# A change to a kernel

A Trainium2 kernel in raw Bass. Each change is traced through the code before it is run; then its result is given, and at the end why.

## The inputs

From the reference program:

~~~python
kernel_name = 'mk_recurrent_d1_jaxref_r4_ee35cf'
_drawn_inputs = setup_inputs
def setup_inputs(seed: int=0):
    np.random.seed(seed)
    _w = jnp.asarray
    def _L0_attn_setup():
        import jax, jax.numpy as jnp
        import numpy as np
        N_HEADS = 16
        ROPE_BASE = 10000.0
        def _rope(x):
            B, L, H, Dh = x.shape
            half = Dh // 2
            inv_freq = 1.0 / ROPE_BASE ** (jnp.arange(0, half, dtype=jnp.float32) / half)
            ang = jnp.arange(L, dtype=jnp.float32)[:, None] * inv_freq[None, :]
            cos = jnp.concatenate([jnp.cos(ang), jnp.cos(ang)], axis=-1).astype(x.dtype)
            sin = jnp.concatenate([jnp.sin(ang), jnp.sin(ang)], axis=-1).astype(x.dtype)
            cos = cos[None, :, None, :]
            sin = sin[None, :, None, :]
            x1, x2 = (x[..., :half], x[..., half:])
            rot = jnp.concatenate([-x2, x1], axis=-1)
            return x * cos + rot * sin
        key = jax.random.key(seed)
        k1, k2, k3 = jax.random.split(key, 3)
        B, L, D = (2, 512, 256)
        x = jax.random.normal(k1, (B, L, D), dtype=jnp.float32)
        w_qkv = jax.random.normal(k2, (3 * D, D), dtype=jnp.float32) * D ** (-0.5)
        w_out = jax.random.normal(k3, (D, D), dtype=jnp.float32) * D ** (-0.5)
        return {'x': x, 'w_qkv': w_qkv, 'w_out': w_out}
    _L0_attn_in = _L0_attn_setup()
    def _L0_ffn_setup():
        import jax, jax.numpy as jnp
        import numpy as np
        B, S, H, E, D = (4, 1024, 256, 8, 64)
        key = jax.random.key(seed)
        k0, k1, k2, k3, k4 = jax.random.split(key, 5)
        scale_h = 1.0 / np.sqrt(H)
        scale_d = 1.0 / np.sqrt(D)
        return {'x': jax.random.normal(k0, (B, S, H), dtype=jnp.float32), 'gate_w': jax.random.normal(k1, (E, H), dtype=jnp.float32) * scale_h, 'wg': jax.random.normal(k2, (E, H, D), dtype=jnp.float32) * scale_h, 'wu': jax.random.normal(k3, (E, H, D), dtype=jnp.float32) * scale_h, 'wd': jax.random.normal(k4, (E, D, H), dtype=jnp.float32) * scale_d}
    _L0_ffn_in = _L0_ffn_setup()
    _d = {'L0_attn_x': _L0_attn_in['x'], 'L0_attn_w_qkv': _L0_attn_in['w_qkv'], 'L0_attn_w_out': _L0_attn_in['w_out'], 'L0_ffn_gate_w': _L0_ffn_in['gate_w'], 'L0_ffn_wg': _L0_ffn_in['wg'], 'L0_ffn_wu': _L0_ffn_in['wu'], 'L0_ffn_wd': _L0_ffn_in['wd']}
    _x0 = _d['L0_attn_x']
    _d['L0_attn_x'] = jax.random.normal(jax.random.fold_in(jax.random.key(seed), 1), (2, 2048, 256), dtype=_x0.dtype)
    del _x0
    return _d
def setup_inputs(seed=0):
    import zlib
    import numpy as np
    out = dict(_drawn_inputs(seed))
    spreads = {}
    factors = {}
    for name, (base, spread) in spreads.items():
        noise = np.random.default_rng([zlib.crc32(name.encode()), seed]).standard_normal(out[name].shape)
        drawn = base * np.exp(spread * noise) if base else spread * noise
        out[name] = jnp.asarray(drawn.astype(out[name].dtype))
    for name, factor in factors.items():
        out[name] = (out[name] * factor).astype(out[name].dtype)
    return out
~~~

## The kernel

This version passes the check below. Parts that the changes do not touch are left out, as marked.

~~~python
import concourse.bass as bass
from concourse import mybir
from contextlib import ExitStack
def layer_kernel(nc, x_in, w_in, wout_in, wg_in, wu_in, wd_in, rope_in, ident_in, rank_in, out):
    F32, BF16, F32R = mybir.dt.float32, mybir.dt.bfloat16, mybir.dt.float32r
    ALU, ACT, AX = mybir.AluOpType, mybir.ActivationFunctionType, mybir.AxisListType
    B, L, D = 2, 2048, 256
    H, DH = 16, 16
    E, DE = 8, 64
    P = 128
    NT = B * L // P
    GT = 4
    NG = NT // GT
    W = GT * P
    KC = D // P
    KB = L // P
    XCUT = (0, GT, 2 * GT, 4 * GT, NT)
    LAG = 2
    EARLY = KB + 4
    NF = NT + E - 1
    ZR = 3
    FG = 3
    XR = 3
    SC = 14
    FB = 2
    QK = 2 * D
    VG = D + E
    NPART = 2
    KR = 3 * DH
    KS = KR + NPART
    ABASE = 64
    HM = 2 * KC
    NM = NPART * HM
    NH = B * H
    QT = L // W
    SCALE = DH ** -0.5
    EPS = 1e-5
    NC = B * KC
    NR = 4
    CP = NH // 2 // NC
    LOADS = 4
    CUTS = 4
    NBB = 3
    PVB = 3
    AB = 4
    AHEAD = KB + 5
    x_v = x_in.rearrange("b (t p) d -> p (b t) d", p=P)
    out_v = out.rearrange("b (t p) d -> p (b t) d", p=P)
    ctx = ExitStack()
    with ctx:
        def sb(name, shape, dt=F32):
            return ctx.enter_context(nc.sbuf_tensor(name, shape, dt))
        def sem(name):
            return ctx.enter_context(nc.semaphore(name))
        parts_d = nc.dram_tensor("parts_d", (NPART, 2, B * D, L), F32, kind="Internal").ap()
        onum_d = nc.dram_tensor("onum_d", (B * D, L), F32, kind="Internal").ap()
        orec_d = nc.dram_tensor("orec_d", (NH, L), F32, kind="Internal").ap()
        xs_d = nc.dram_tensor("xs_d", (NF * P, D), F32, kind="Internal").ap()
        ys_d = nc.dram_tensor("ys_d", (NF * P, D), F32, kind="Internal").ap()
        x_sb = sb("x_sb", [P, NT, D])
        v_sb = sb("v_sb", [P, NT, D])
        gate = sb("gate", [P, NT, D])
        rope = sb("rope", [P, NT, 3 * DH // 2])
        ident = sb("ident", [P, P])
        before_b = sb("before_b", [P, P], BF16)
        ones_b = sb("ones_b", [P, P], BF16)
        rank = sb("rank", [P, E])
        mean = sb("mean", [P, NT])
        rstd = sb("rstd", [P, NT])
        qs = [sb(f"qs{i}", [P, L]) for i in range(2)]
        ks = [sb(f"ks{i}", [P, L]) for i in range(2)]
        ARENA = 18800
        arena = sb("arena", [P, ARENA])
        at = [0]
        def cut(shape, dt=F32):
            n = 1
            for s in shape:
                n *= s
            words = n * (2 if dt == BF16 else 4) // 4
            flat = arena[:, at[0]:at[0] + words]
            at[0] += words
            assert at[0] <= ARENA
            if dt == BF16:
                flat = flat.bitcast(BF16)
            if len(shape) == 1:
                return flat
            names = "abcd"[:len(shape)]
            return flat.rearrange(f"p ({' '.join(names)}) -> p {' '.join(names)}", **dict(zip(names, shape)))
        w_sb = cut([KC, QK + VG])
        xnT = [cut([KC, W]) for _ in range(2)]
        qk_s = [cut([QK]) for _ in range(GT)]
        setup_at = at[0]
        stats = cut([NT, 6])
        tmp = cut([4, NT])
        at[0] = setup_at
        ra = [cut([QK]) for _ in range(2)]
        rb = [cut([QK]) for _ in range(2)]
        rq = [cut([QK]) for _ in range(2)]
        logits = cut([NT, E])
        GROUPS_END = at[0]
        at[0] = 0
        onum = cut([NC, L])
        orec = cut([L])
        HEADS_AT = at[0]
        assert HEADS_AT >= GROUPS_END
        at[0] = 0
# ... lines 107 to 116 left out
        at[0] = HEADS_AT
# ... lines 118 to 126 left out
        after_prob, at[0] = at[0], res_at
        res = [cut([2, D]) for _ in range(NR)]
        assert at[0] <= after_prob
        at[0] = after_prob
# ... lines 131 to 134 left out
        after_zeros, at[0] = at[0], zeros_at
# ... lines 136 to 143 left out
        at[0] = after_zeros
# ... lines 145 to 153 left out
        ps = ctx.enter_context(nc.psum_tensor("ps", [P, 8, 512], F32))
        def bank_b(i):
            return ps[:, i, :].bitcast(BF16)
        x_loaded = [sem(f"x_loaded{i}") for i in range(len(XCUT) - 1)]
        first_loaded = sem("first_loaded")
        weights_loaded = sem("weights_loaded")
        stats_done = sem("stats_done")
        dve_step = sem("dve_step")
        var_ready = sem("var_ready")
        std_ready = sem("std_ready")
        centered = sem("centered")
        xn_ready = sem("xn_ready")
        xt_done = sem("xt_done")
        xt_out = sem("xt_out")
        qkv_done = sem("qkv_done")
        qkv_out = sem("qkv_out")
        rotated = sem("rotated")
# ... lines 171 to 201 left out
        first_ones = sem("first_ones")
# ... lines 203 to 224 left out
        PSTORES = 16 * NPART * 2
        NW = 2
        NP = NH // 2
        BUSES = [[len(range((i - s) % NBB, KB * QT, NBB)) for i in range(NBB)] for s in range(2)]
        PAIR_BUSES = [BUSES[0][i] + BUSES[1][i] for i in range(NBB)]
        NB2 = KB // 2
        ENDT = KB // 2
        SETUP_STEPS = 14
        from_one = [*pv_done, *exp_done, *o_out, *o_stored, *a_reduced, *spread_in, *rec_stored]
        counters_set = sem("counters_set")
        def past(n):
            return n + 1
        def b_bank(s, kb, c):
            return (kb * QT + c + s) % NBB
        def b_before(pi, s, kb, c):
            bank = b_bank(s, kb, c)
            return pi * PAIR_BUSES[bank] + (s * BUSES[0][bank] + (kb * QT + c) // NBB)
        block = ctx.enter_context(nc.Block())
        def stack_loads(eng, head, qstack, kstack, base, done):
            rows = bass.ds(head * DH, DH)
            eng.dma_start(qstack[base:base + 2 * DH, :],
                          parts_d[0, 0, rows, :].unsqueeze(0).to_broadcast([2, DH, L])).then_inc(done, 16)
            eng.dma_start(qstack[base + 2 * DH:base + 3 * DH, :], parts_d[1, 0, rows, :]).then_inc(done, 16)
            eng.dma_start(kstack[base:base + 2 * DH, :], parts_d[:, 1, rows, :]).then_inc(done, 16)
            eng.dma_start(kstack[base + 2 * DH:base + 3 * DH, :], parts_d[0, 1, rows, :]).then_inc(done, 16)
        @block.sync
        def _(sp):
            for i, (lo, hi) in enumerate(zip(XCUT, XCUT[1:])):
                sp.dma_start(x_sb[:, lo:hi, :], x_v[:, lo:hi, :]).then_inc(x_loaded[i], 16)
            sp.wait_ge(counters_set, 1)
            def clear_rows(i):
                sp.wait_ge(pads_zeroed, 1)
                sp.dma_start(xs_d[i * ZR * P:(i + 1) * ZR * P, :].rearrange("(p z) d -> p z d", z=ZR),
                             zeros).then_inc(rows_zeroed, 16)
            for p in range(NT // 2):
                b, t = divmod(p, KB // 2)
                sp.wait_ge(pt_out, 2 * p + 2)
                for m in range(NPART * 2):
                    a, qk = divmod(m, 2)
                    sp.dma_start(parts_d[a, qk, b * D:(b + 1) * D, t * 2 * P:(t + 1) * 2 * P].rearrange(
                        "(c p) t -> p c t", p=P),
                        pst[p % 2][:, m * KC:(m + 1) * KC, :]).then_inc(parts_stored[p % 2], 16)
                if p == NT // 4 - 1:
                    for i in range(2):
                        sp.wait_ge(parts_stored[i], PSTORES * NT // 8)
                    sp.wait_ge(first_ones, 2)
                    stack_loads(sp, 0, qs[0], ks[0], ABASE, a_loaded[0])
                if p == NT // 4:
                    stack_loads(sp, 0, qs[0], ks[0], 0, loaded[0])
                if p == NT // 4 + 1:
                    stack_loads(sp, 1, qs[1], ks[1], ABASE, a_loaded[1])
                if p == NT // 4 + 2:
                    stack_loads(sp, 1, qs[1], ks[1], 0, loaded[1])
                if p < NF // ZR:
                    clear_rows(p)
            def load_a(head, s):
                stack_loads(sp, head, qs[s], ks[s], ABASE, a_loaded[s])
            def load(head, s):
                stack_loads(sp, head, qs[s], ks[s], 0, loaded[s])
            def shift(head, s):
                sp.wait_ge(mrow_ready, head + 1)
                for q in range(4):
                    sp.dma_start(qs[s][KR:KS, :].rearrange("a (t q i) -> a t q i", q=4, i=32)[:, :, q, :],
                                 mrow[32 * q:32 * (q + 1), :]).then_inc(shift_loaded[s], 16)
            def store_sums(head, s, pi):
                sp.wait_ge(o_out[s], past(pi + 1))
                sp.wait_ge(rec_stored[s], past(pi * 16))
                sp.dma_start(spread[s], osb[s][0:P:32, :]).then_inc(spread_in[s], 16)
                for c in range(QT):
                    sp.dma_start(onum_d[bass.ds(head * DH, DH), c * W:(c + 1) * W],
                                 osb[s][32 * c + 1:32 * c + 1 + DH, :]).then_inc(o_stored[s], 16)
            def store_inverse(head, s, pi):
                sp.wait_ge(rec_ready[s], pi + 1 + s)
                sp.dma_start(orec_d[bass.ds(head, 1), :].rearrange("h (c t) -> (h c) t", t=L // P),
                             spread[s]).then_inc(rec_stored[s], 16)
            def load_chunk(m, p0, p1):
                rows = slice(p0 * 2 * DH, p1 * 2 * DH)
                heads = slice((m * CP + p0) * 2, (m * CP + p1) * 2)
                if m:
                    sp.wait_ge(chunk_weighed, m)
                for s in range(2):
                    sp.wait_ge(o_stored[s], past(16 * QT * (m * CP + p1)))
                sp.dma_start(onum[rows, m, :], onum_d[m * P + rows.start:m * P + rows.stop, :]).then_inc(chunk_loaded, 16)
                for s in range(2):
                    sp.wait_ge(rec_stored[s], past(16 * (m * CP + p1)))
                src = orec_d[heads, :].unsqueeze(1).to_broadcast([(p1 - p0) * 2, DH, L])
                sp.dma_start(orec[rows, :], src).then_inc(chunk_loaded, 16)
            shift(0, 0)
            for i in range(2):
# ... lines 314 to 316 left out
            def load_sorted(g):
                if g >= XR:
                    sp.wait_ge(xs_turned, (g - XR + 1) * FG)
                sp.dma_start(xs[g % XR], xs_d[g * FG * P:(g + 1) * FG * P, :].rearrange(
                    "(z p) d -> p z d", p=P)).then_inc(xs_loaded[g % XR], 16)
            def store_sorted(g):
                sp.wait_ge(y_out, (g + 1) * FG)
                sp.dma_start(ys_d[g * FG * P:(g + 1) * FG * P, :].rearrange("(z p) d -> p z d", p=P),
                             ysb[g % XR]).then_inc(y_stored[g % XR], 16)
            def load_experts():
                sp.wait_ge(won_ready, 1)
                for k in range(KC):
                    for i, src in enumerate((wg_in, wu_in)):
                        sp.dma_start(wgu[:, k, :, i * DE:(i + 1) * DE],
                                     src[:, k, :].rearrange("p (e f) -> p e f", f=DE)).then_inc(expert_weights, 16)
                for i in range(2):
                    sp.dma_start(wd2[0:DE, :, :].rearrange("p (c i) d -> p c i d", i=2)[:, :, i, :],
                                 wd_in[i * DE:(i + 1) * DE, :, :]).then_inc(expert_weights, 16)
            def experts():
                sp.wait_ge(rows_sorted, 16 * NT)
                for g in range(XR):
                    load_sorted(g)
                for g in range(NF // FG):
                    if XR <= g + XR - 1 < NF // FG:
                        load_sorted(g + XR - 1)
                    store_sorted(g)
# ... lines 343 to 362 left out
            for m in range(NC):
# ... lines 364 to 366 left out
                if m == 0:
                    for i in range(XR):
                        sp.wait_ge(y_stored[i], 16 * len(range(i, NF // FG, XR)))
                if not peeled:
                    load_chunk(m, 0, CP)
# ... lines 372 to 376 left out
        def _(act):
            for dst, src in ((ident[:], ident_in), (w_sb, w_in)):
                act.dma_start(dst, src).then_inc(first_loaded, 16)
            for dst, src in ((rope[:], rope_in), (rank[:], rank_in)):
                act.dma_start(dst, src).then_inc(weights_loaded, 16)
            act.dma_start(wo_sb, wout_in).then_inc(wo_loaded, 16)
            act.wait_ge(counters_set, 1)
            act.wait_ge(var_ready, 1)
            nc.scalar.activation(tmp[:, 3, 0:GT], tmp[:, 2, 0:GT], ACT.Sqrt).then_inc(std_ready, 1)
            def xt_copy(n, i):
                act.wait_ge(xt_done, n * 2 + (i + 1))
                if n > 1:
                    act.wait_ge(qkv_done, (n - 1) * GT)
                nc.scalar.copy(xnT[n % 2][:, :, i * 2 * P:(i + 1) * 2 * P],
                               ps[:, 4, :].rearrange("p (k t) -> p k t", k=KC)).then_inc(xt_out, 1)
            def qkv_copy(t):
                o = 2 * (t % 2)
                act.wait_ge(qkv_done, t + 1)
                if t >= GT:
                    act.wait_ge(rotated, t - GT + 1)
                nc.scalar.copy(qk_s[t % GT], ps[:, o, :])
                nc.scalar.copy(v_sb[:, t:t + 1, :], ps[:, o + 1, 0:D].unsqueeze(1))
                nc.scalar.copy(logits[:, t, :], ps[:, o + 1, D:VG]).then_inc(qkv_out, 1)
            def high_part(t):
                p, half = divmod(t, 2)
                act.wait_ge(pt_done, t + 1)
                if p >= 2 and half == 0:
                    act.wait_ge(parts_stored[p % 2], p // 2 * PSTORES)
                nc.scalar.copy(pst[p % 2][:, 0:HM, half * P:(half + 1) * P].bitcast(F32R),
                               ps[:, 5, :].rearrange("p (m t) -> p m t", m=HM)).then_inc(hi_out, 1)
            xt_copy(0, 0)
            xt_copy(0, 1)
            act.wait_ge(var_ready, 2)
            nc.scalar.activation(tmp[:, 3, GT:NT], tmp[:, 2, GT:NT], ACT.Sqrt).then_inc(std_ready, 1)
            for t in range(NT):
                n, j = divmod(t, GT)
                qkv_copy(t)
                if j < 2 and n + 1 < NG:
                    xt_copy(n + 1, j)
                if t >= LAG:
                    high_part(t - LAG)
            for t in range(NT - LAG, NT):
                high_part(t)
            act.wait_ge(counts_done, 1)
            nc.scalar.copy(counts, ps[:, 0, 0:2 * E]).then_inc(counts_out, 1)
            for i in range(2):
                act.wait_ge(parts_stored[i], PSTORES * NT // 4)
            def turned_out(i):
                act.wait_ge(xs_turned, i + 1)
                nc.scalar.copy(xsT[i % 2], ps[:, AB, 0:D].rearrange("p (k t) -> p k t", k=KC)).then_inc(xs_out, 1)
            def experts():
                turned_out(0)
                for i in range(NF + 2):
                    if i < NF:
                        act.wait_ge(hid_done, i + 1)
                        if i >= 2:
                            act.wait_ge(inter_ready, i - 1)
                        nc.scalar.activation(hr[i % 2], ps[:, AB + 1, 0:DE], ACT.Relu).then_inc(relu_done, 1)
                    if i + 1 < NF:
                        turned_out(i + 1)
                    if i >= 2:
                        act.wait_ge(y_done, i - 1)
                        g, z = divmod(i - 2, FG)
                        if g >= XR and z == 0:
                            act.wait_ge(y_stored[g % XR], g // XR * 16)
                        nc.scalar.activation(ysb[g % XR][:, z, :], ps[:, AB + 3, 0:D], ACT.Silu).then_inc(y_out, 1)
                act.wait_ge(xs_out, NF)
                nc.scalar.activation(xsT[0][:, 0, 0:1], xsT[0][:, 0, 0:1], ACT.Exp)
            def sums_out(s, pi):
                act.wait_ge(pv_done[1], past(pi * KB + (s + 1) * NB2))
                act.wait_ge(spread_in[s], past(pi * 16))
                act.wait_ge(o_stored[s], past(pi * (16 * QT)))
                nc.scalar.copy(osb[s], ps[:, PVB, :]).then_inc(o_out[s], 1)
            def exps(pi, s, first):
                for kb in range(KB):
                    act.wait_ge(pv_done[kb % 2], past(pi * KB + (s * NB2 + kb // 2)))
                    for c in range(QT):
                        bank = b_bank(s, kb, c)
                        act.wait_ge(scored[bank], b_before(pi, s, kb, c) + 1)
                        nc.scalar.activation(prob[kb % 2][:, c * W:(c + 1) * W], ps[:, bank, :], ACT.Exp,
                                             scale=SCALE).then_inc(exp_done[bank], 1)
                        if kb == 0 and c == 2 and not first:
                            sums_out(1 - s, pi - 1 + s)
# ... lines 460 to 469 left out
            for b in range(B):
                for i in range(ENDT):
                    n = b * ENDT + i
                    act.wait_ge(res_ready[n % NR], n // NR + 1)
                    act.dma_start(out_v[:, 2 * n:2 * n + 2, :], res[n % NR]).then_inc(res_stored[n % NR], 16)
            for i in range(NR):
                act.wait_ge(res_stored[i], 16 * B * ENDT // NR)
        @block.vector
        def _(dve):
            base, count = [0], [0]
            def link(ins, wait=True):
                count[0] += 1
                ins.then_inc(dve_step, 1)
                if wait:
                    dve.wait_ge(dve_step, base[0] + count[0])
            def moments(k, pieces):
                ts = slice(XCUT[pieces[0]], XCUT[pieces[-1] + 1])
                for i in pieces:
                    dve.wait_ge(x_loaded[i], 16)
                    for t in range(XCUT[i], XCUT[i + 1]):
                        nc.vector.bn_stats(stats[:, t, :], x_sb[:, t, :]).then_inc(stats_done, 1)
                dve.wait_ge(stats_done, ts.stop)
                link(nc.vector.tensor_tensor(mean[:, ts], stats[:, ts, 1], stats[:, ts, 4], ALU.add))
                link(nc.vector.tensor_scalar(mean[:, ts], mean[:, ts], 0.5, None, ALU.mult))
                link(nc.vector.tensor_tensor(tmp[:, 0, ts], stats[:, ts, 1], stats[:, ts, 4], ALU.subtract))
                link(nc.vector.tensor_tensor(tmp[:, 0, ts], tmp[:, 0, ts], tmp[:, 0, ts], ALU.mult))
                link(nc.vector.tensor_tensor(tmp[:, 1, ts], stats[:, ts, 2], stats[:, ts, 5], ALU.add))
                link(nc.vector.tensor_scalar(tmp[:, 1, ts], tmp[:, 1, ts], 1.0 / D, EPS, ALU.mult, ALU.add))
                nc.vector.scalar_tensor_tensor(out=tmp[:, 2, ts], in0=tmp[:, 0, ts], scalar=0.25, in1=tmp[:, 1, ts],
                                               op0=ALU.mult, op1=ALU.add).then_inc(var_ready, 1)
                dve.wait_ge(std_ready, k + 1)
                link(nc.vector.reciprocal(rstd[:, ts], tmp[:, 3, ts]))
            dve.wait_ge(counters_set, 1)
            for i in range(2):
                nc.vector.memset(ks[i][32:64, :], -1.0).then_inc(first_ones, 1)
            dve.wait_ge(first_loaded, 16 * 2)
            moments(0, (0,))
            for j in range(GT):
                ins = nc.vector.tensor_scalar(gate[:, j, :], x_sb[:, j, :], mean[:, j:j + 1], rstd[:, j:j + 1],
                                              ALU.subtract, ALU.mult)
            ins.then_inc(xn_ready, 1)
            moments(1, (1, 2, 3))
            dve.wait_ge(weights_loaded, 16 * NW)
            def rotate(t):
                tab = rope[:, t:t + 1, :]
                hd = DH // 2
                dve.wait_ge(qkv_out, t + 1)
                q2 = qk_s[t % GT].rearrange("p (h d) -> p h d", d=hd)
                q4 = qk_s[t % GT].rearrange("p (h a d) -> p h a d", a=2, d=hd)
                u4 = ra[t % 2].rearrange("p (h d) -> p h d", d=hd)
                b4 = rb[t % 2].rearrange("p (h a d) -> p h a d", a=2, d=hd)
                if t >= 2:
                    dve.wait_ge(rope_done, t - 1)
                nc.vector.tensor_tensor(u4, q2, tab[:, :, 0:hd].to_broadcast([P, 2 * QK // DH, hd]), ALU.mult)
                nc.vector.tensor_tensor(b4[:, :, 0, :], q4[:, :, 1, :],
                                        tab[:, :, 2 * hd:3 * hd].to_broadcast([P, QK // DH, hd]), ALU.mult)
                nc.vector.tensor_tensor(b4[:, :, 1, :], q4[:, :, 0, :],
                                        tab[:, :, hd:2 * hd].to_broadcast([P, QK // DH, hd]), ALU.mult).then_inc(rotated, 1)
            def low_part(t):
                dve.wait_ge(hi_out, t + 1)
                p, half = divmod(t, 2)
                here = slice(half * P, (half + 1) * P)
                nc.vector.tensor_tensor(pst[p % 2][:, HM:NM, here].bitcast(F32R),
                                        ps[:, 5, :].rearrange("p (m t) -> p m t", m=HM),
                                        pst[p % 2][:, 0:HM, here], ALU.subtract).then_inc(pt_out, 1)
            def reduce_early(t, u):
                dve.wait_ge(a_scored[u], t + 1)
                nc.vector.tensor_reduce(most[0][:, t, u:u + 1], ps[:, 6:8, :], AX.XY, ALU.max).then_inc(a_reduced[u], 1)
            assert count[0] == SETUP_STEPS
            for t in range(NT):
                if t >= EARLY:
                    reduce_early(t - EARLY, 0)
                rotate(t)
                if t >= EARLY:
                    reduce_early(t - EARLY, 1)
                if t >= LAG:
                    low_part(t - LAG)
            for t in range(NT - LAG, NT):
                low_part(t)
            nc.vector.memset(spread[1], 1.0)
            def reduce(t, head_slot, tile, u):
                dve.wait_ge(a_scored[u], t + 1)
                nc.vector.tensor_reduce(most[head_slot][:, tile, u:u + 1], ps[:, AB + 2 * u:AB + 2 + 2 * u, :], AX.XY,
                                        ALU.max).then_inc(a_reduced[u], 1)
            def cut_maxima(k, head, head_slot, slot_before=None, uses=None):
                if k == 0:
                    for u in range(2):
                        dve.wait_ge(a_reduced[u], past(head * KB + KB))
                    link(nc.vector.tensor_reduce(best_m, most[head_slot], AX.X, ALU.max), wait=False)
                else:
                    dve.wait_ge(dve_step, base[0] + count[0])
                if k == 1:
                    link(nc.vector.tensor_copy(mpart[:, 0:KB].bitcast(F32R), best_m), wait=False)
# ... lines 563 to 569 left out
            routed = [0]
            def route(ins):
                routed[0] += 1
                ins.then_inc(route_step, 1)
                dve.wait_ge(route_step, routed[0])
            def choose():
                full = [P, NT, E]
                dve.wait_ge(rows_zeroed, 16 * (NF // ZR))
                route(nc.vector.tensor_reduce(best_l, logits, AX.X, ALU.max))
                route(nc.vector.tensor_tensor(hit, logits, best_l.unsqueeze(2).to_broadcast(full), ALU.is_equal))
                route(nc.vector.tensor_tensor(hit, hit, rank[:].unsqueeze(1).to_broadcast(full), ALU.mult))
                route(nc.vector.tensor_reduce(best_l, hit, AX.X, ALU.max))
                nc.vector.tensor_tensor(won, hit, best_l.unsqueeze(2).to_broadcast(full), ALU.is_equal).then_inc(won_ready, 1)
                nc.vector.memset(ends[0][:, 0:E], 0.0)
                route(nc.vector.memset(ends[1][:, 0:E], 0.0))
# ... lines 585 to 599 left out
                route(nc.vector.tensor_tensor(past_end, tile_no.unsqueeze(2).to_broadcast([P, NF, E]),
                                              end.unsqueeze(1).to_broadcast([P, NF, E]), ALU.is_ge))
                route(nc.vector.tensor_reduce(expert_f, past_end, AX.X, ALU.add))
                route(nc.vector.tensor_scalar(expert_f, expert_f, float(E - 1), None, ALU.min))
                nc.vector.tensor_copy(expert, expert_f).then_inc(expert_ready, 1)
            choose()
            for t in range(NT - EARLY, KB):
                for u in range(2):
                    reduce(t, 0, t, u)
            base[0], count[0] = SETUP_STEPS, 0
            for k in range(CUTS):
                cut_maxima(k, 0, 0)
            for t in range(KB, AHEAD):
# ... lines 613 to 615 left out
            def invert(s, n):
                dve.wait_ge(spread_in[s], past(n * 16))
                nc.vector.reciprocal(spread[s], spread[s]).then_inc(rec_ready[s], 1)
# ... lines 619 to 630 left out
            def pair(pi, last_pair):
                for s in range(2):
                    for kb in range(KB):
                        step(pi, last_pair, s, kb)
            def experts():
                for i in range(NF + 1):
                    if i < NF:
                        dve.wait_ge(relu_done, i + 1)
                        nc.vector.tensor_tensor(hu[i % 2], hr[i % 2], ps[:, AB + 1, DE:2 * DE], ALU.mult).then_inc(hu_ready, 1)
                        dve.wait_ge(hu_ready, i + 1)
                        if i == 0:
# ... lines 642 to 644 left out
                        nc.vector.tensor_tensor(inter[i % 2][:, 0:DE], hu[i % 2], hr[i % 2],
                                                ALU.mult).then_inc(inter_ready, 1)
                    if i >= 1:
                        dve.wait_ge(inter_turned, i)
# ... lines 649 to 665 left out
            for b in range(B):
                for i in range(ENDT):
                    n = b * ENDT + i
                    if n == ENDT - 2:
                        dve.wait_ge(chunk_loaded, 16 * 2 * (NC + 1))
                        for t in range(QT):
                            sl = onum[:, NC - 1, t * W:(t + 1) * W]
                            nc.vector.tensor_tensor(sl, sl, orec[:, t * W:(t + 1) * W], ALU.mult).then_inc(normed, 1)
                    if n == 0:
                        dve.wait_ge(gate_ready, 16 * NT)
# ... lines 676 to 683 left out
        def _(pool):
            for counter in from_one:
                pool.sem_inc(counter, 1)
            pool.sem_inc(counters_set, 1)
            def step(ins):
                done[0] += 1
                ins.then_inc(pool_step, 1)
                pool.wait_ge(pool_step, done[0])
            done = [0]
            TT = nc.gpsimd.tensor_tensor
# ... lines 694 to 697 left out
            nc.gpsimd.iota(tile_no, [[1, NF]], base=0, channel_multiplier=0, allow_small_or_imprecise_dtypes=True)
            for i in range(2):
                nc.gpsimd.memset(held[i][:, 0:KB, :], 0.0)
            for s in range(2):
                ins = nc.gpsimd.memset(vst[s], 1.0)
            ins.then_inc(consts_ready, 1)
            pool.wait_ge(dve_step, SETUP_STEPS)
            def normal(n):
                tiles = slice(n * GT, (n + 1) * GT)
                TT(gate[:, tiles, :], x_sb[:, tiles, :], mean[:, tiles].unsqueeze(2).to_broadcast([P, GT, D]),
                   ALU.subtract).then_inc(centered, 1)
                pool.wait_ge(centered, n)
                TT(gate[:, tiles, :], gate[:, tiles, :], rstd[:, tiles].unsqueeze(2).to_broadcast([P, GT, D]),
                   ALU.mult).then_inc(xn_ready, 1)
            def add_turned(t):
                pool.wait_ge(rotated, t + 1)
                if t >= 2:
                    pool.wait_ge(pt_done, t - 1)
                TT(rq[t % 2], ra[t % 2], rb[t % 2], ALU.add).then_inc(rope_done, 1)
            normal(1)
            normal(2)
            for t in range(NT):
                add_turned(t)
                n, j = divmod(t, GT)
                if j == 2 and n + 3 < NG:
                    normal(n + 3)
            def route():
                pool.wait_ge(won_ready, 1)
                d, i = 1, 0
                while d < NT:
                    if d == 1:
                        step(nc.gpsimd.tensor_copy(held[1][:, KB:, :], won))
                        i = 1
                    a, b = held[i], held[1 - i]
                    step(TT(b[:, KB:, :], a[:, KB:, :], a[:, KB - d:KB - d + NT, :], ALU.add))
                    i, d = 1 - i, 2 * d
                so_far = held[i]
                nc.gpsimd.tensor_copy(own_b, so_far[:, KB + NT - 1, :]).then_inc(own_ready, 1)
                return so_far
            def place(so_far):
                pool.wait_ge(off_ready, 1)
                full = [P, NT, E]
                step(TT(hit, so_far[:, KB:, :], off.unsqueeze(1).to_broadcast(full), ALU.add))
                step(TT(hit, hit, won, ALU.mult))
                for n in (4, 2):
                    step(TT(hit[:, :, 0:n], hit[:, :, 0:n], hit[:, :, n:2 * n], ALU.add))
                step(TT(pos_f.unsqueeze(2), hit[:, :, 0:1], hit[:, :, 1:2], ALU.add))
                step(nc.gpsimd.tensor_copy(pos, pos_f))
                pool.wait_ge(rows_zeroed, 16 * (NF // ZR))
                pool.wait_ge(xn_ready, NG)
            def scatter(lo, hi):
                for t in range(lo, hi):
                    if t:
                        pool.wait_ge(rows_sorted, 16 * t)
                    nc.gpsimd.indirect_dma_start(xs_d, bass.IndirectOffsetOnAxis(ap=pos[:, t:t + 1], axis=0),
                                                 gate[:, t, :], None).then_inc(rows_sorted, 16)
            def collect(lo, hi):
                if lo == 0:
                    for i in range(XR):
                        pool.wait_ge(y_stored[i], 16 * len(range(i, NF // FG, XR)))
                    pool.wait_ge(rows_sorted, 16 * NT)
                for t in range(lo, hi):
                    if t:
                        pool.wait_ge(gate_ready, 16 * t)
                    nc.gpsimd.indirect_dma_start(gate[:, t, :], None, ys_d,
                                                 bass.IndirectOffsetOnAxis(ap=pos[:, t:t + 1], axis=0)).then_inc(gate_ready, 16)
            def stage(b, j, s, pi):
                pool.wait_ge(o_out[s], past(pi))
                h = j * 2 + s
                pool.wait_ge(consts_ready, 1)
                nc.gpsimd.tensor_copy(vst[s][:, :, 1:1 + DH],
                                      v_sb[:, b * KB:(b + 1) * KB, bass.ds(h * DH, DH)]).then_inc(v_staged[s], 1)
            def weigh(m):
                pool.wait_ge(chunk_loaded, 16 * 2 * (m + 1))
                nc.gpsimd.tensor_tensor(onum[:, m, :], onum[:, m, :], orec, ALU.mult).then_inc(chunk_weighed, 1)
# ... lines 773 to 804 left out
        def _(pe):
            pe.wait_ge(counters_set, 1)
            pe.wait_ge(first_loaded, 16 * 2)
            def turn_x(n, i):
                pe.wait_ge(xn_ready, n + 1)
                if n or i:
                    pe.wait_ge(xt_out, n * 2 + i)
                for j in range(2 * i, 2 * i + 2):
                    for k in range(KC):
                        last = nc.tensor.transpose(ps[:, 4, (2 * k + j % 2) * P:(2 * k + j % 2 + 1) * P],
                                                   gate[:, n * GT + j, k * P:(k + 1) * P], ident[:])
                last.then_inc(xt_done, 1)
            def qkv(t):
# ... lines 818 to 828 left out
                last.then_inc(qkv_done, 1)
            def turn_q(t):
                pe.wait_ge(rope_done, t + 1)
                if t:
                    pe.wait_ge(pt_out, t)
                for q in range(HM):
                    last = nc.tensor.transpose(ps[:, 5, q * P:(q + 1) * P], rq[t % 2][:, q * P:(q + 1) * P], ident[:])
                last.then_inc(pt_done, 1)
            def score_early(t, u):
                if u:
                    pe.wait_ge(a_reduced[0], past(t + 1))
                elif t:
                    pe.wait_ge(a_reduced[1], past(t))
                else:
                    pe.wait_ge(a_loaded[0], 16 * LOADS)
                for h in range(2):
                    last = nc.tensor.matmul(ps[:, 6 + h, :], qs[0][ABASE:ABASE + KR, t * P:(t + 1) * P].bitcast(F32R),
                                            ks[0][ABASE:ABASE + KR, (2 * u + h) * W:(2 * u + h + 1) * W].bitcast(F32R),
                                            start=True, stop=True)
                last.then_inc(a_scored[u], 1)
# ... lines 849 to 855 left out
                if j < 2 and n + 1 < NG:
                    turn_x(n + 1, j)
                if t >= LAG:
                    turn_q(t - LAG)
                if t >= EARLY:
                    score_early(t - EARLY, 1)
            for t in range(NT - LAG, NT):
                turn_q(t)
            def score_a(t, head_slot, tile, c):
                u, half = divmod(c, 2)
                if half == 0:
                    pe.wait_ge(a_reduced[u], past(t))
                ins = nc.tensor.matmul(ps[:, AB + c, :], qs[head_slot][ABASE:ABASE + KR, tile * P:(tile + 1) * P].bitcast(F32R),
                                       ks[head_slot][ABASE:ABASE + KR, c * W:(c + 1) * W].bitcast(F32R), start=True, stop=True)
                if half:
                    ins.then_inc(a_scored[u], 1)
            def score(pi, s, kb, c):
                bank = b_bank(s, kb, c)
                pe.wait_ge(exp_done[bank], past(b_before(pi, s, kb, c)))
                nc.tensor.matmul(ps[:, bank, :], ks[s][0:KS, kb * P:(kb + 1) * P].bitcast(F32R),
                                 qs[s][0:KS, c * W:(c + 1) * W].bitcast(F32R), start=True, stop=True).then_inc(scored[bank], 1)
            def weigh_values(pi, s, kb):
                if kb == 0:
                    pe.wait_ge(v_staged[s], pi + 1)
                    pe.wait_ge(o_out[1 - s], past(pi + s))
                for c in range(1, QT):
                    pe.wait_ge(exp_done[b_bank(s, kb, c)], past(b_before(pi, s, kb, c) + 1))
                for c in range(QT):
                    last = nc.tensor.matmul(ps[32 * c:32 * (c + 1), PVB, :], vst[s][:, kb, :],
                                            prob[kb % 2][:, c * W:(c + 1) * W],
                                            start=(kb == 0), stop=(kb == KB - 1))
                last.then_inc(pv_done[kb % 2], 1)
            pe.wait_ge(pt_out, NT)
            pe.wait_ge(qkv_out, NT)
            for t in range(NT - EARLY, AHEAD):
                if t == KB:
                    pe.wait_ge(a_loaded[1], 16 * LOADS)
                for c in range(QT):
                    score_a(t, t // KB, t % KB, c)
            pe.wait_ge(own_ready, 1)
            nc.tensor.matmul(ps[:, 0, 0:E], before_b[:], own_b, start=True, stop=True)
            nc.tensor.matmul(ps[:, 0, E:2 * E], ones_b[:], own_b, start=True, stop=True).then_inc(counts_done, 1)
            pe.wait_ge(counts_out, 1)
            pe.wait_ge(loaded[0], 16 * LOADS)
            pe.wait_ge(shift_loaded[0], 64)
            for c in range(QT - 1):
                score(0, 0, 0, c)
            def pair(pi, last_pair):
                for s in range(2):
                    for kb in range(KB):
# ... lines 906 to 911 left out
                        if with_a and ahead % KB == 0:
                            pe.wait_ge(a_loaded[a_slot], (pi + 2) * (16 * LOADS))
                        for c in range(QT):
                            if c == 0:
                                score(pi, s, kb, QT - 1)
                            elif with_b:
                                if c == 1 and kb == KB - 1:
                                    pe.wait_ge(loaded[b_slot], (pi + 1 + s) * (16 * LOADS))
                                    pe.wait_ge(shift_loaded[b_slot], (pi + 1 + s) * 64)
                                score(b_pi, b_slot, (kb + 1) % KB, c - 1)
# ... lines 922 to 924 left out
            def turn_sorted(i):
                g, z = divmod(i, FG)
                if z == 0:
                    pe.wait_ge(xs_loaded[g % XR], (g // XR + 1) * 16)
                if i:
                    pe.wait_ge(xs_out, i)
                for k in range(KC):
                    last = nc.tensor.transpose(ps[:, AB, k * P:(k + 1) * P], xs[g % XR][:, z, k * P:(k + 1) * P], ident[:])
                last.then_inc(xs_turned, 1)
# ... lines 934 to 994 left out
def kernel(L0_attn_x, L0_attn_w_qkv, L0_attn_w_out, L0_ffn_gate_w, L0_ffn_wg, L0_ffn_wu, L0_ffn_wd):
# ... lines 996 to 999 left out
    def rows(a):
        return np.ascontiguousarray(a.reshape(-1, 128, a.shape[-1]).transpose(1, 0, 2))
# ... lines 1002 to 1007 left out
    arrays = {
# ... lines 1009 to 1014 left out
        "rope": np.tile(rows(table), (1, x.shape[0], 1)),
        "ident": np.eye(128, dtype=np.float32),
        "rank": np.tile(np.arange(e, 0, -1, dtype=np.float32), (128, 1)),
# ... lines 1018 to 1020 left out
    for name, a in arrays.items():
        feed[f"in_{name}"] = a
        args.append(nc.dram_tensor(f"in_{name}", a.shape, mybir.dt.from_np(a.dtype), kind="ExternalInput").ap())
    args.append(nc.dram_tensor("out", x.shape, mybir.dt.float32, kind="ExternalOutput").ap())
# ... lines 1025 to 1028 left out
~~~

## The check

Each version is built for the chip and then run in the instruction-level simulator with its race detector on. The run must end, and the outputs must be finite and agree with the reference within bounds. A version can fail by a data race, a semaphore race, a deadlock, NaN or inf, wrong values, a read of memory that it has not written, or a refusal by the build. The simulator fills memory that was never written with NaN and refuses most reads of bytes that still belong to an earlier tile. The race detector takes semaphore waits and drains, with what follows from them, as order. Queue order serves between TensorE's matmuls and transposes, except in the row-tile case below; on another engine it does not order a compute instruction's write after an earlier compute instruction's read, whatever the distance. It also counts as data races, when nothing orders them, two engines on one PSUM bank and 32-partition quadrant, reads included; two matmuls from different row tiles of one tiling mode into one bank and quadrant; and two Pool instructions in which different Q7 cores both read or both write the same 16 partitions, the cores being counted from each operand's start partition. A wait on an engine's compute instruction covers its earlier compute instructions. Most reads of SBUF or PSUM bytes last written under another tensor's name are refused, padding included.

## Change 1, to the kernel above

~~~diff
--- before.py
+++ after.py
@@ -38,7 +38,7 @@
     NC = B * KC
     NR = 4
     CP = NH // 2 // NC
-    LOADS = 4
+    LOADS = 6
     CUTS = 4
     NBB = 3
     PVB = 3
@@ -67,6 +67,8 @@
         rank = sb("rank", [P, E])
         mean = sb("mean", [P, NT])
         rstd = sb("rstd", [P, NT])
+        shift_x = sb("shift_x", [P, NT])
+        table_in = sb("table_in", [P, 2])
         qs = [sb(f"qs{i}", [P, L]) for i in range(2)]
         ks = [sb(f"ks{i}", [P, L]) for i in range(2)]
         ARENA = 18800
@@ -89,10 +91,8 @@
         w_sb = cut([KC, QK + VG])
         xnT = [cut([KC, W]) for _ in range(2)]
         qk_s = [cut([QK]) for _ in range(GT)]
-        setup_at = at[0]
         stats = cut([NT, 6])
         tmp = cut([4, NT])
-        at[0] = setup_at
         ra = [cut([QK]) for _ in range(2)]
         rb = [cut([QK]) for _ in range(2)]
         rq = [cut([QK]) for _ in range(2)]
@@ -161,7 +161,7 @@
         dve_step = sem("dve_step")
         var_ready = sem("var_ready")
         std_ready = sem("std_ready")
-        centered = sem("centered")
+        norm_ready = sem("norm_ready")
         xn_ready = sem("xn_ready")
         xt_done = sem("xt_done")
         xt_out = sem("xt_out")
@@ -229,7 +229,7 @@
         PAIR_BUSES = [BUSES[0][i] + BUSES[1][i] for i in range(NBB)]
         NB2 = KB // 2
         ENDT = KB // 2
-        SETUP_STEPS = 14
+        SETUP_STEPS = 7 * (len(XCUT) - 1)
         from_one = [*pv_done, *exp_done, *o_out, *o_stored, *a_reduced, *spread_in, *rec_stored]
         counters_set = sem("counters_set")
         def past(n):
@@ -242,11 +242,10 @@
         block = ctx.enter_context(nc.Block())
         def stack_loads(eng, head, qstack, kstack, base, done):
             rows = bass.ds(head * DH, DH)
-            eng.dma_start(qstack[base:base + 2 * DH, :],
-                          parts_d[0, 0, rows, :].unsqueeze(0).to_broadcast([2, DH, L])).then_inc(done, 16)
-            eng.dma_start(qstack[base + 2 * DH:base + 3 * DH, :], parts_d[1, 0, rows, :]).then_inc(done, 16)
-            eng.dma_start(kstack[base:base + 2 * DH, :], parts_d[:, 1, rows, :]).then_inc(done, 16)
-            eng.dma_start(kstack[base + 2 * DH:base + 3 * DH, :], parts_d[0, 1, rows, :]).then_inc(done, 16)
+            for i, (q_part, k_part) in enumerate(((0, 0), (0, 1), (1, 0))):
+                at = base + i * DH
+                eng.dma_start(qstack[at:at + DH, :], parts_d[q_part, 0, rows, :]).then_inc(done, 16)
+                eng.dma_start(kstack[at:at + DH, :], parts_d[k_part, 1, rows, :]).then_inc(done, 16)
         @block.sync
         def _(sp):
             for i, (lo, hi) in enumerate(zip(XCUT, XCUT[1:])):
@@ -264,6 +263,8 @@
                     sp.dma_start(parts_d[a, qk, b * D:(b + 1) * D, t * 2 * P:(t + 1) * 2 * P].rearrange(
                         "(c p) t -> p c t", p=P),
                         pst[p % 2][:, m * KC:(m + 1) * KC, :]).then_inc(parts_stored[p % 2], 16)
+                for i in range(2 * p, min(2 * p + 2, NF // ZR)):
+                    clear_rows(i)
                 if p == NT // 4 - 1:
                     for i in range(2):
                         sp.wait_ge(parts_stored[i], PSTORES * NT // 8)
@@ -275,8 +276,6 @@
                     stack_loads(sp, 1, qs[1], ks[1], ABASE, a_loaded[1])
                 if p == NT // 4 + 2:
                     stack_loads(sp, 1, qs[1], ks[1], 0, loaded[1])
-                if p < NF // ZR:
-                    clear_rows(p)
             def load_a(head, s):
                 stack_loads(sp, head, qs[s], ks[s], ABASE, a_loaded[s])
             def load(head, s):
@@ -380,9 +379,21 @@
             for dst, src in ((rope[:], rope_in), (rank[:], rank_in)):
                 act.dma_start(dst, src).then_inc(weights_loaded, 16)
             act.dma_start(wo_sb, wout_in).then_inc(wo_loaded, 16)
+            def root(k):
+                ts = slice(XCUT[k], XCUT[k + 1])
+                act.wait_ge(var_ready, k + 1)
+                nc.scalar.activation(tmp[:, 3, ts], tmp[:, 2, ts], ACT.Sqrt).then_inc(std_ready, 1)
+            def normal(t):
+                if t % GT == 0:
+                    act.wait_ge(norm_ready, max(k for k in range(len(XCUT) - 1) if XCUT[k] <= t) + 1)
+                ins = nc.scalar.activation(gate[:, t, :], x_sb[:, t, :], ACT.Identity, bias=shift_x[:, t:t + 1],
+                                           scale=rstd[:, t:t + 1])
+                if t % GT == GT - 1:
+                    ins.then_inc(xn_ready, 1)
             act.wait_ge(counters_set, 1)
-            act.wait_ge(var_ready, 1)
-            nc.scalar.activation(tmp[:, 3, 0:GT], tmp[:, 2, 0:GT], ACT.Sqrt).then_inc(std_ready, 1)
+            act.wait_ge(first_ones, 1)
+            nc.scalar.activation(table_in[32:64, 0:1], ks[0][32:64, 0:1], ACT.Sqrt, scale=0.0)
+            root(0)
             def xt_copy(n, i):
                 act.wait_ge(xt_done, n * 2 + (i + 1))
                 if n > 1:
@@ -406,17 +417,24 @@
                                ps[:, 5, :].rearrange("p (m t) -> p m t", m=HM)).then_inc(hi_out, 1)
             xt_copy(0, 0)
             xt_copy(0, 1)
-            act.wait_ge(var_ready, 2)
-            nc.scalar.activation(tmp[:, 3, GT:NT], tmp[:, 2, GT:NT], ACT.Sqrt).then_inc(std_ready, 1)
+            root(1)
+            for t in range(GT, 2 * GT):
+                normal(t)
+            root(2)
             for t in range(NT):
                 n, j = divmod(t, GT)
                 qkv_copy(t)
                 if j < 2 and n + 1 < NG:
                     xt_copy(n + 1, j)
+                if t == 2 * GT - 1:
+                    root(3)
+                if t + 2 * GT < NT:
+                    normal(t + 2 * GT)
                 if t >= LAG:
                     high_part(t - LAG)
             for t in range(NT - LAG, NT):
                 high_part(t)
+            nc.scalar.activation(table_in[32:64, 1:2], ks[0][32:64, 0:1], ACT.Exp, scale=0.0)
             act.wait_ge(counts_done, 1)
             nc.scalar.copy(counts, ps[:, 0, 0:2 * E]).then_inc(counts_out, 1)
             for i in range(2):
@@ -482,12 +500,11 @@
                 ins.then_inc(dve_step, 1)
                 if wait:
                     dve.wait_ge(dve_step, base[0] + count[0])
-            def moments(k, pieces):
-                ts = slice(XCUT[pieces[0]], XCUT[pieces[-1] + 1])
-                for i in pieces:
-                    dve.wait_ge(x_loaded[i], 16)
-                    for t in range(XCUT[i], XCUT[i + 1]):
-                        nc.vector.bn_stats(stats[:, t, :], x_sb[:, t, :]).then_inc(stats_done, 1)
+            def statistics(lo, hi):
+                for t in range(lo, hi):
+                    nc.vector.bn_stats(stats[:, t, :], x_sb[:, t, :]).then_inc(stats_done, 1)
+            def moments(k):
+                ts = slice(XCUT[k], XCUT[k + 1])
                 dve.wait_ge(stats_done, ts.stop)
                 link(nc.vector.tensor_tensor(mean[:, ts], stats[:, ts, 1], stats[:, ts, 4], ALU.add))
                 link(nc.vector.tensor_scalar(mean[:, ts], mean[:, ts], 0.5, None, ALU.mult))
@@ -497,18 +514,30 @@
                 link(nc.vector.tensor_scalar(tmp[:, 1, ts], tmp[:, 1, ts], 1.0 / D, EPS, ALU.mult, ALU.add))
                 nc.vector.scalar_tensor_tensor(out=tmp[:, 2, ts], in0=tmp[:, 0, ts], scalar=0.25, in1=tmp[:, 1, ts],
                                                op0=ALU.mult, op1=ALU.add).then_inc(var_ready, 1)
+            def inverse(k):
+                ts = slice(XCUT[k], XCUT[k + 1])
                 dve.wait_ge(std_ready, k + 1)
                 link(nc.vector.reciprocal(rstd[:, ts], tmp[:, 3, ts]))
+                nc.vector.scalar_tensor_tensor(out=shift_x[:, ts], in0=mean[:, ts], scalar=-1.0, in1=rstd[:, ts],
+                                               op0=ALU.mult, op1=ALU.mult).then_inc(norm_ready, 1)
             dve.wait_ge(counters_set, 1)
             for i in range(2):
                 nc.vector.memset(ks[i][32:64, :], -1.0).then_inc(first_ones, 1)
-            dve.wait_ge(first_loaded, 16 * 2)
-            moments(0, (0,))
-            for j in range(GT):
-                ins = nc.vector.tensor_scalar(gate[:, j, :], x_sb[:, j, :], mean[:, j:j + 1], rstd[:, j:j + 1],
-                                              ALU.subtract, ALU.mult)
-            ins.then_inc(xn_ready, 1)
-            moments(1, (1, 2, 3))
+            for k in range(2):
+                dve.wait_ge(x_loaded[k], 16)
+                statistics(XCUT[k], XCUT[k + 1])
+                moments(k)
+                inverse(k)
+                if k == 0:
+                    for j in range(GT):
+                        ins = nc.vector.tensor_scalar(gate[:, j, :], x_sb[:, j, :], mean[:, j:j + 1], rstd[:, j:j + 1],
+                                                      ALU.subtract, ALU.mult)
+                    ins.then_inc(xn_ready, 1)
+            dve.wait_ge(x_loaded[2], 16)
+            statistics(XCUT[2], XCUT[3])
+            moments(2)
+            inverse(2)
+            dve.wait_ge(x_loaded[3], 16)
             dve.wait_ge(weights_loaded, 16 * NW)
             def rotate(t):
                 tab = rope[:, t:t + 1, :]
@@ -535,7 +564,6 @@
             def reduce_early(t, u):
                 dve.wait_ge(a_scored[u], t + 1)
                 nc.vector.tensor_reduce(most[0][:, t, u:u + 1], ps[:, 6:8, :], AX.XY, ALU.max).then_inc(a_reduced[u], 1)
-            assert count[0] == SETUP_STEPS
             for t in range(NT):
                 if t >= EARLY:
                     reduce_early(t - EARLY, 0)
@@ -544,8 +572,16 @@
                     reduce_early(t - EARLY, 1)
                 if t >= LAG:
                     low_part(t - LAG)
-            for t in range(NT - LAG, NT):
-                low_part(t)
+                if t < 2 * GT:
+                    statistics(XCUT[3] + 2 * t, XCUT[3] + 2 * t + 2)
+                if t == 2 * GT - 1:
+                    moments(3)
+                    inverse(3)
+                    assert count[0] == SETUP_STEPS
+            for t in range(NT, NT + LAG):
+                reduce_early(t - EARLY, 0)
+                low_part(t - LAG)
+                reduce_early(t - EARLY, 1)
             nc.vector.memset(spread[1], 1.0)
             def reduce(t, head_slot, tile, u):
                 dve.wait_ge(a_scored[u], t + 1)
@@ -603,7 +639,7 @@
                 route(nc.vector.tensor_scalar(expert_f, expert_f, float(E - 1), None, ALU.min))
                 nc.vector.tensor_copy(expert, expert_f).then_inc(expert_ready, 1)
             choose()
-            for t in range(NT - EARLY, KB):
+            for t in range(NT + LAG - EARLY, KB):
                 for u in range(2):
                     reduce(t, 0, t, u)
             base[0], count[0] = SETUP_STEPS, 0
@@ -701,26 +737,13 @@
             for s in range(2):
                 ins = nc.gpsimd.memset(vst[s], 1.0)
             ins.then_inc(consts_ready, 1)
-            pool.wait_ge(dve_step, SETUP_STEPS)
-            def normal(n):
-                tiles = slice(n * GT, (n + 1) * GT)
-                TT(gate[:, tiles, :], x_sb[:, tiles, :], mean[:, tiles].unsqueeze(2).to_broadcast([P, GT, D]),
-                   ALU.subtract).then_inc(centered, 1)
-                pool.wait_ge(centered, n)
-                TT(gate[:, tiles, :], gate[:, tiles, :], rstd[:, tiles].unsqueeze(2).to_broadcast([P, GT, D]),
-                   ALU.mult).then_inc(xn_ready, 1)
             def add_turned(t):
                 pool.wait_ge(rotated, t + 1)
                 if t >= 2:
                     pool.wait_ge(pt_done, t - 1)
                 TT(rq[t % 2], ra[t % 2], rb[t % 2], ALU.add).then_inc(rope_done, 1)
-            normal(1)
-            normal(2)
             for t in range(NT):
                 add_turned(t)
-                n, j = divmod(t, GT)
-                if j == 2 and n + 3 < NG:
-                    normal(n + 3)
             def route():
                 pool.wait_ge(won_ready, 1)
                 d, i = 1, 0
@@ -859,8 +882,10 @@
                     turn_q(t - LAG)
                 if t >= EARLY:
                     score_early(t - EARLY, 1)
-            for t in range(NT - LAG, NT):
-                turn_q(t)
+            for t in range(NT, NT + LAG):
+                score_early(t - EARLY, 0)
+                turn_q(t - LAG)
+                score_early(t - EARLY, 1)
             def score_a(t, head_slot, tile, c):
                 u, half = divmod(c, 2)
                 if half == 0:
@@ -887,7 +912,7 @@
                 last.then_inc(pv_done[kb % 2], 1)
             pe.wait_ge(pt_out, NT)
             pe.wait_ge(qkv_out, NT)
-            for t in range(NT - EARLY, AHEAD):
+            for t in range(NT + LAG - EARLY, AHEAD):
                 if t == KB:
                     pe.wait_ge(a_loaded[1], 16 * LOADS)
                 for c in range(QT):
~~~

### Trace

1. The hunks in order.
- `LOADS` goes from 4 to 6.
- `shift_x` and `table_in` are added in SBUF.
- `stats` and `tmp` no longer share arena words with `ra`.
- `centered` becomes `norm_ready`.
- `SETUP_STEPS` becomes 7 * 4 = 28.
- `stack_loads` becomes six 16-row DMAs.
- `clear_rows` runs two per trip, earlier in the trip.
- ACT gains `root(k)`, `normal(t)` and two table-warming activations that read `ks[0][32:64, 0:1]`.
- DVE gets `statistics`, `moments`, `inverse`, with piece 3 inside the tile loop.
- DVE and PE each run the early scoring two trips longer (banks 6, 7), and the later loops start at 14 instead of 12.
- Pool loses `normal`.

2. Do the six loads match the four they replace? The old q rows were part 0, 0, 1 and the old k rows part 0, 1, 0. The new triples (0,0), (0,1), (1,0) give the same at base, base+16 and base+32. Six DMAs of 16 give 96 = 16 * `LOADS`. `at = base + i * DH` is a local name of `stack_loads`, so the outer list `at` is untouched. Closed.

3. Does the arena still fit? In words: `w_sb` 1552, `xnT` 2048, `qk_s` 2048, `stats` 192, `tmp` 128, `ra`, `rb` and `rq` 3072, `logits` 256. That makes 9296. `HEADS_AT` is 4 * 2048 + 2048 = 10240, so `assert HEADS_AT >= GROUPS_END` holds.

In bytes per partition outside PSUM: three 32768-byte tensors 98304, `rope` 3072, `ident` 512, two bf16 tables 512, `rank` 32, `mean` and `rstd` 256, `qs` and `ks` 32768, arena 75200, new 128 + 8. The sum is 210792 against about 208 KiB. Any tensor made in a left-out line is not counted.

4. `clear_rows`: NF = 39, so 13 clears. Trips 0 to 5 issue two each and trip 6 issues one. The total stays 13 * 16, as `choose` awaits. Closed.

5. Setup on DVE and ACT. For k = 0, `moments(0)` brings `var_ready` to 1, `root(0)` brings `std_ready` to 1, and `inverse(0)` brings `norm_ready` to 1. DVE then normalizes tiles 0 to 3.

ACT next does `xt_copy(0, 0)` and `xt_copy(0, 1)`, which need only group 0 on PE. `root(1)` then meets `var_ready` 2, and `normal(4..7)` waits `norm_ready` 2. `root(2)` meets `var_ready` 3, which DVE issues without needing anything later from ACT. The chain moves on into both tile loops with `var_ready` = 3 and `std_ready` = 3.

6. Now the piece inside the tile loops. Can DVE reach `moments(3)`? The DVE trip order is `rotate(t)`, then `if t >= LAG: low_part(t - LAG)`, then `statistics`, and at `t == 2 * GT - 1` `moments(3)` and `inverse(3)`. With GT = 4 that is t = 7.

Trip 0: `rotate(0)`, statistics of tiles 16 and 17. Trip 2: `low_part(0)` waits `hi_out` 1. Trip 6: `low_part(4)` waits `hi_out` 5. Trip 7: `rotate(7)`, then `low_part(5)` with `dve.wait_ge(hi_out, t + 1)`, which is `hi_out` >= 6. Only after it come tiles 30 and 31 and `moments(3)`, whose last instruction raises `var_ready` to 4.

7. Who raises `hi_out` to 6? Only `high_part` increments it, once per tile, so the sixth is `high_part(5)`. ACT runs `high_part(t - LAG)` at the end of trip t, so `high_part(5)` belongs to trip 7.

ACT trip 7 is `qkv_copy(7)`, no `xt_copy` as j = 3, then `if t == 2 * GT - 1: root(3)`, then `normal(15)`, then `high_part(5)`. `root(3)` begins with `act.wait_ge(var_ready, k + 1)`, which is `var_ready` >= 4. When ACT stands there, `high_part(0)` to `high_part(4)` have run and `hi_out` is 5.

So DVE stands at `hi_out` >= 6 until ACT passes `root(3)`, and ACT stands at `var_ready` >= 4 until DVE passes `low_part(5)`.

8. Can anything else meet either wait? `from_one` lists neither `hi_out` nor `var_ready`, so `pool.sem_inc` gives no extra count. The calls of `moments` are k = 0, 1, 2 before the loop and 3 inside it, so `var_ready` is exactly 3 at that point. Each engine takes its own stream in order (the Trainium skill, PSUM page, states strict FIFO for the ScalarE and VectorE queues), so neither wait can be stepped over. The cycle holds on every schedule.

9. Remaining places. The longer early loops pair up: PE and DVE both do (12, 0), part 30, (12, 1), then (13, 0), part 31, (13, 1). `score_a(14)` waits `a_reduced[u]` at `past(14)` = 15, after fourteen reductions, tiles 0 to 13. That closes.

The Exp warm-up reads `ks[0][32:64, 0:1]` after `high_part(31)`. The base-0 load of head 0 writes rows 32 to 47 of that tensor, and the printed ACT waits do not include `loaded[0]`. Later store counts do not cover it: the Trainium skill's DMA page says completion is not FIFO per issuing engine. That would be an unordered read against a write, but it stands after trip 31, which ACT never reaches.

The Sqrt warm-up waits `first_ones` 1, which the memset of `ks[0]` raises, so its bytes are written. `shift_x` is written by `inverse` before `norm_ready` admits `normal`.

10. Ranking. The cross-wait at trip 7 between `root(3)` before `high_part(5)` on ACT and `low_part(5)` before `moments(3)` on DVE is certain and comes first. The Exp warm-up read is a possible data race much later and is not reached. The forecast is that the run stops with ACT on `var_ready` and DVE on `hi_out`, PE, Pool and SP then running dry behind them.

Verdict before the run: it deadlocks (chance of passing: 3 in 100).

### Result

The version deadlocked.

~~~text
DeadlockException: Deadlock detected!
simulate(): machine quiescent with 20 timeline(s) still parked — deadlock:
  core 0 I-1330: parked on SemWait { wait: SyncWait { sync_type: semaphore, id: 108, ant_name: Some("var_ready"), wait_mode: sem_ge_imm, wait_value: Some(4), wait_reg: None }, receive_overhead_ns: 8 }
  core 0 I-3159: parked on SemWait { wait: SyncWait { sync_type: semaphore, id: 119, ant_name: Some("hi_out"), wait_mode: sem_ge_imm, wait_value: Some(6), wait_reg: None }, receive_overhead_ns: 7 }
[cut]
~~~

## Trying a fix

Step 7 found it: I-1330 is ACT in `root(3)` wanting `var_ready` 4, I-3159 is DVE in `low_part(5)` wanting `hi_out` 6; the message is cut thereafter. `root(3)` must follow `high_part(5)`. Step 9's unordered read of `ks[0]` by the Exp warm-up is mended too.

~~~diff
--- before.py
+++ after.py
@@ -427,13 +427,13 @@
                 if j < 2 and n + 1 < NG:
                     xt_copy(n + 1, j)
-                if t == 2 * GT - 1:
-                    root(3)
                 if t + 2 * GT < NT:
                     normal(t + 2 * GT)
                 if t >= LAG:
                     high_part(t - LAG)
+                if t == 2 * GT - 1:
+                    root(3)
             for t in range(NT - LAG, NT):
                 high_part(t)
-            nc.scalar.activation(table_in[32:64, 1:2], ks[0][32:64, 0:1], ACT.Exp, scale=0.0)
+            nc.scalar.activation(table_in[32:64, 1:2], rstd[32:64, 0:1], ACT.Exp, scale=0.0)
             act.wait_ge(counts_done, 1)
             nc.scalar.copy(counts, ps[:, 0, 0:2 * E]).then_inc(counts_out, 1)
~~~

`high_part(5)` raises `hi_out` to 6 before ACT waits for `var_ready` 4, so DVE reaches `moments(3)`. `normal(15)` needs no fourth `norm_ready`; `normal(16)` first waits for it in trip 8, after `root(3)`. The Exp warm-up now reads `rstd`, written before that wait and rewritten by no printed line. Left-out users of the moved arena words and of the `choose` chain remain the risk, since the first run never reached them. Chance of passing: 85 in 100.

The patched version passed the check.

The run confirms that the cycle is gone, in the simulator and not on a chip. The patch cures it; the change stays, with `root(3)` now behind `high_part(5)`. By the printed code, moving the statistics of tiles 30 and 31, `moments(3)` and `inverse(3)` ahead of `low_part(5)` on DVE would also serve (not run). The statistics must move too, since `moments(3)` waits for `stats_done` 32. "unordered read of `ks[0]`" is false: `high_part(30)` awaits full counts of 16-engine stores issued after that load. The `rstd` hunk was unneeded, and no run tested it alone.

## Why change 1 failed

The deciding rule comes from the code: two in-order streams must not each wait for an increment that the other issues only behind its own wait. Before the change, the second `Sqrt` activation and its moments for all remaining tiles stood ahead of both tile loops, so neither met the pipeline's handshakes. The Trainium skill's page on hangs lists unsatisfiable semaphore waits as a cause, so a chip would hang too (not run).

The trace in hindsight. Steps 6 to 8 decided it and hold. Recounted and right: 96 per six loads, 9296 arena words, 210792 bytes, 28 setup steps, 13 clears. Step 3 noted unseen tensors; the build raised no space refusal.

Step 9's claim that later store counts leave the Exp warm-up read of `ks[0][32:64, 0:1]` unordered is false. `high_part(30)` waits for seven rounds of odd-trip stores, the last from p = 13, issued after the loads at p = 8; the next odd round, p = 15, is not yet issued, so the count cannot be filled early. The Trainium skill's DMA page says that each engine's increment lands only after its earlier writes. These stores have 128 partitions outermost, so all 16 engines report, and the load's writes have landed. The page's warning about completion order concerns a later DMA on fewer engines. Step 10 is wrong in the same way where it calls that read a possible data race. The patched version reads `rstd` there, so its run does not test the old read.

To carry over. When a producer-consumer handshake is inserted into two engines' existing software-pipelined loops, write out both engines' waits and increments for the trip where it falls, and check that no wait, new or old, stands before an increment that the other engine must see before it can raise the awaited count.
